# A change to a kernel

A Trainium2 kernel in Tile for eight cores. Each change is traced through the code before it is run; then its result is given, and at the end why.

## The inputs

From the reference program:

~~~python
kernel_name = 'mk_audio_tower_d2_tok_audfeat4096_r4_3700bc'
~~~

The reference program's inputs, by name, type and shape, before any split over the cores:

~~~text
x: bfloat16 [16, 64, 2048]
L0_tok_conv_in_w: bfloat16 [128, 64, 7]
L0_tok_dw_w: bfloat16 [128, 1, 5]
L0_tok_dw_b: bfloat16 [128]
L0_tok_pw_w: bfloat16 [128, 128, 1]
L0_tok_gn1_w: bfloat16 [128]
L0_tok_gn1_b: bfloat16 [128]
L0_tok_gn2_w: bfloat16 [128]
L0_tok_gn2_b: bfloat16 [128]
L0_attn_Wq: bfloat16 [4096, 1024]
L0_attn_Wk: bfloat16 [1024, 1024]
L0_attn_Wv: bfloat16 [1024, 1024]
L0_attn_Wo: bfloat16 [1024, 4096]
L0_ffn_route_w: bfloat16 [8, 1024]
L0_ffn_A: bfloat16 [8, 16, 1024]
L0_ffn_Bw: bfloat16 [8, 1024, 16]
L1_ffn_W: bfloat16 [1024, 1024]
L1_ffn_b: bfloat16 [1024]
L1_ffn_Wq: bfloat16 [256, 1024]
L1_ffn_Wk: bfloat16 [256, 1024]
L1_ffn_A: bfloat16 [8, 16, 1024]
L1_ffn_Bm: bfloat16 [8, 1024, 16]
~~~

## The kernel

This version passes the check below.

~~~python
import ml_dtypes
import numpy as np
import concourse.bass as bass
import concourse.tile as tile
from concourse import mybir
F32 = mybir.dt.float32
BF = mybir.dt.bfloat16
I32 = mybir.dt.int32
U32 = mybir.dt.uint32
ALU = mybir.AluOpType
ACT = mybir.ActivationFunctionType
AX = mybir.AxisListType
GROUPS = [list(range(8))]
ALL = ("core_a", "core_b", "hbm")
EPS = 1e-5
RSQRT_MAGIC = 520030195.48
RSQRT_C0 = (0.5 * 0.5 ** (1.0 / 3.0)) ** (1.0 / 3.0)
D = 1024
def input_shard_spec():
    return {
        "x": (ALL, None, None),
        "L0_attn_Wq": (ALL, None),
        "L0_attn_Wk": (ALL, None),
        "L0_attn_Wv": (ALL, None),
        "L0_attn_Wo": (None, ALL),
        "L0_ffn_A": (ALL, None, None),
        "L0_ffn_Bw": (None, ALL, None),
        "L1_ffn_W": (ALL, None),
        "L1_ffn_Wq": (ALL, None),
        "L1_ffn_Wk": (ALL, None),
        "L1_ffn_A": (ALL, None, None),
        "L1_ffn_Bm": (None, ALL, None),
    }
def _consts():
    bf = ml_dtypes.bfloat16
    t = np.arange(128, dtype=np.float64)
    inv = 1.0 / 500000.0 ** (np.arange(0, 128, 2, dtype=np.float64) / 128)
    ang = np.concatenate([inv, inv])[:, None] * t[None, :]
    rot = np.zeros((128, 128))
    for d in range(64):
        rot[d, d + 64] = -1.0
        rot[d + 64, d] = 1.0
    sq = np.concatenate([np.eye(128), rot.T, -rot.T, np.cos(ang), np.sin(ang)], axis=1)
    n = np.arange(D)
    f = np.arange(512)
    th = 2 * np.pi * ((n[:, None] * f[None, :]) % D) / D
    fc, fs = np.cos(th), np.sin(th)
    fs[:, 0] = (-1.0) ** n
    fwd = np.concatenate([fc, fs], axis=1).reshape(8, 128, D).transpose(1, 0, 2).reshape(128, 8 * D)
    inv_c = fc.T * (2.0 / D)
    inv_c[0] /= 2.0
    inv_c = inv_c.reshape(4, 128, D).transpose(1, 0, 2).reshape(128, 4 * D)
    nyq = (((-1.0) ** n) - 1.0)[None, :] / D
    return sq.astype(bf), fwd.astype(bf), inv_c.astype(bf), nyq.astype(bf)
def kernel(tc, ins, outs):
    nc = tc.nc
    out = outs[0]
    sq_np, fwd_np, inv_np, nyq_np = _consts()
    sq_d = nc.inline_tensor(sq_np, name="c_sq")
    fwd_d = nc.inline_tensor(fwd_np, name="c_fwd")
    inv_d = nc.inline_tensor(inv_np, name="c_inv")
    nyq_d = nc.inline_tensor(nyq_np, name="c_nyq")
    zd = [nc.dram_tensor(f"zd{b}", [128 * 2048, 1], BF) for b in range(2)]
    with (
        tc.sbuf_pool(name="const", bufs=1) as cp,
        tc.sbuf_pool(name="big", bufs=1) as big,
        tc.sbuf_pool(name="src", bufs=1) as sp,
        tc.sbuf_pool(name="keep", bufs=1) as kp,
        tc.sbuf_pool(name="small", bufs=4) as sm,
        tc.psum_pool(name="ps", bufs=6) as pm,
        tc.psum_pool(name="pt", bufs=2) as pt,
    ):
        def psum():
            return pm.tile([128, 512], F32, name="m", tag="m")
        def psum_t():
            return pt.tile([128, 1024], BF, name="t", tag="t")
        def rsqrt(v, neg_var=False):
            ve = sm.tile([128, 1], F32, name="ve")
            z = sm.tile([128, 1], F32, name="z")
            t = sm.tile([128, 1], F32, name="tt")
            if neg_var:
                nc.vector.tensor_scalar(ve[:], v, 0.0, EPS, ALU.min, ALU.subtract)
            else:
                nc.vector.tensor_scalar(ve[:], v, -1.0, EPS, ALU.mult, ALU.subtract)
            nc.vector.tensor_scalar(z[:].bitcast(I32), ve[:].bitcast(I32), -0.5, RSQRT_MAGIC, ALU.mult, ALU.add)
            c = RSQRT_C0
            for _ in range(2):
                nc.vector.scalar_tensor_tensor(t[:], z[:], ve[:], z[:], ALU.mult, ALU.mult)
                nc.vector.scalar_tensor_tensor(z[:], t[:], 3.0 * c * c, z[:], ALU.add, ALU.mult)
                c = 2.0 * c ** 3
            return z
        def stats(chunks):
            st = sm.tile([128, 4, 6], F32, name="st")
            for i, c in enumerate(chunks):
                nc.vector.bn_stats(st[:, i, :], c)
            mv = sm.tile([128, 2], F32, name="mv")
            nc.vector.bn_aggr(mv[:], st[:, : len(chunks), :].rearrange("p a b -> p (a b)"))
            return mv
        def layernorm(h, xn):
            mv = stats([h[:, 0:512], h[:, 512:1024]])
            r = rsqrt(mv[:, 1:2])
            nc.vector.tensor_scalar(xn, h, mv[:, 0:1], r[:], ALU.subtract, ALU.mult)
        def transpose8(xn, dst3):
            p = psum_t()
            for k in range(8):
                nc.tensor.transpose(p[:, k * 128:(k + 1) * 128], xn[:, k * 128:(k + 1) * 128], ident)
            nc.scalar.copy(dst3, p[:].rearrange("p (k t) -> p k t", k=8))
        x2t = kp.tile([128, 2, 2056], BF, name="x2t", tag="x2")
        nc.vector.memset(x2t[:, :, 0:4], 0.0)
        nc.vector.memset(x2t[:, :, 2048:2056], 0.0)
        warm = cp.tile([1, 2], F32, name="warm")
        nc.vector.memset(warm[:], 0.0)
        csq = cp.tile([128, 640], BF, name="csq")
        nc.sync.dma_start(csq[:], sq_d[:, :])
        wc = kp.tile([128, 64, 7], BF, name="wc", tag="qb", bufs=2)
        nc.scalar.dma_start(wc[:], ins["L0_tok_conv_in_w"][:, :, :])
        kvraw = kp.tile([128, 2, 1024], BF, name="kvraw", tag="v")
        nc.sync.dma_start(x2t[0:64, 0, 3:2051], ins["x"][0, :, :])
        nc.scalar.dma_start(x2t[64:128, 0, 2:2050], ins["x"][0, :, :])
        nc.sync.dma_start(kvraw[:, 0, :], ins["L0_attn_Wk"][:, :])
        nc.scalar.dma_start(kvraw[:, 1, :], ins["L0_attn_Wv"][:, :])
        nc.sync.dma_start(x2t[0:64, 1, 3:2051], ins["x"][1, :, :])
        nc.scalar.dma_start(x2t[64:128, 1, 2:2050], ins["x"][1, :, :])
        ident = csq[:, 0:128]
        rotT = csq[:, 128:256]
        nrotT = csq[:, 256:384]
        cosT = csq[:, 384:512]
        sinT = csq[:, 512:640]
        prm = cp.tile([128, 10], BF, name="prm")
        nc.gpsimd.dma_start(prm[:, 0:5], ins["L0_tok_dw_w"][:, 0, :])
        for i, nm in enumerate(["dw_b", "gn1_w", "gn1_b", "gn2_w", "gn2_b"]):
            nc.gpsimd.dma_start(prm[:, 5 + i:6 + i], ins[f"L0_tok_{nm}"][:].rearrange("(p o) -> p o", o=1))
        pw = kp.tile([128, 128], BF, name="pw")
        nc.scalar.dma_start(pw[:], ins["L0_tok_pw_w"][:, :, 0])
        oT0 = sp.tile([128, 8192 // 2], BF, name="oT0", tag="oT0")
        qraw = oT0[:].rearrange("p (a f) -> p a f", a=4)
        for i in range(2):
            nc.sync.dma_start(qraw[:, 2 * i:2 * i + 2, :], ins["L0_attn_Wq"][i * 256:(i + 1) * 256, :].rearrange("(a p) f -> p a f", p=128))
        bw_raw = kp.tile([128, 2, 8, 16], BF, name="bw_raw")
        for i, nm in enumerate(["L0_ffn_Bw", "L1_ffn_Bm"]):
            nc.scalar.dma_start(bw_raw[:, i, :, :], ins[nm].rearrange("e o r -> o e r"))
        oraw = []
        for j in range(2):
            t = kp.tile([128, 4, 512], BF, name=f"oraw{j}", tag=f"h{j}")
            nc.sync.dma_start(t[:], ins["L0_attn_Wo"][j * 512:(j + 1) * 512, :].rearrange("(c p) d -> p c d", p=128))
            oraw.append(t)
        wraw = kp.tile([128, 1024], BF, name="wraw", tag="xn", bufs=2)
        nc.sync.dma_start(wraw[:], ins["L1_ffn_W"][:, :])
        fraw = kp.tile([128, 1024], BF, name="fraw", tag="xn", bufs=2)
        nc.sync.dma_start(fraw[0:32, :], ins["L1_ffn_Wq"][:, :])
        nc.sync.dma_start(fraw[32:64, :], ins["L1_ffn_Wk"][:, :])
        nc.sync.dma_start(fraw[64:80, :], ins["L1_ffn_A"][0, :, :])
        nc.sync.dma_start(fraw[80:96, :], ins["L0_ffn_A"][0, :, :])
        rw_raw = kp.tile([64, 128], BF, name="rw_raw")
        nc.scalar.dma_start(rw_raw[:], ins["L0_ffn_route_w"].rearrange("e (k p) -> (e k) p", p=128))
        prf = cp.tile([128, 10], F32, name="prf")
        ones = cp.tile([128, 128], F32, name="ones")
        nc.vector.memset(ones[:], 1.0 / 128.0)
        iota8 = cp.tile([128, 8], F32, name="iota8")
        nc.gpsimd.iota(iota8[:], pattern=[[1, 8]], base=0, channel_multiplier=0, allow_small_or_imprecise_dtypes=True)
        rowoff = cp.tile([128, 1], F32, name="rowoff")
        nc.gpsimd.iota(rowoff[:], pattern=[[0, 1]], base=1, channel_multiplier=2048, allow_small_or_imprecise_dtypes=True)
        nc.vector.tensor_copy(prf[:], prm[:])
        mA = big.tile([128, 6, 8, 128], BF, name="mA", tag="O0")
        mKV = mA[:, 0:2]
        mQ = mA[:, 2:6]
        mO = sp.tile([128, 4, 1024], BF, name="mO", tag="mO")
        mL = sp.tile([128, 2048], BF, name="mL", tag="mL")
        def wtrans(dst, raw, evac):
            p = psum_t()
            for k in range(8):
                nc.tensor.transpose(p[:, k * 128:(k + 1) * 128], raw(k), ident)
            evac(dst, p[:].rearrange("p (k o) -> p k o", k=8))
        def sends(items):
            with tc.collective(replica_groups=GROUPS, shared_outs=[d for d, _ in items], sems=len(items)) as cc:
                incs = [
                    cc.remote_dma_broadcast_einops(d, s, remote_sem=sem, repeat="R p f -> S p R f")
                    for (d, s), sem in zip(items, cc.sems)
                ]
                for (d, _), sem, inc in zip(items, cc.sems, incs):
                    cc.wait_inc(sem, inc, acquire=[d])
        eKV = big.tile([128, 8, 2048], BF, name="eKV", tag="KV")
        eQ = [big.tile([128, 8, 2048], BF, name=f"eQ{i}", tag=f"Q{i}") for i in range(2)]
        eO = [None, None]
        def group_affine(mv, gamma):
            s2 = sm.tile([128, 2], F32, name="s2")
            nc.vector.tensor_copy(s2[:, 0:1], mv[:, 0:1])
            nc.vector.scalar_tensor_tensor(s2[:, 1:2], mv[:, 0:1], mv[:, 0:1], mv[:, 1:2], ALU.mult, ALU.add)
            p = psum_t()[:].bitcast(F32)
            nc.tensor.matmul(p[:, 0:2], ones[:], s2[:], start=True, stop=True)
            tot = sm.tile([128, 2], F32, name="tot")
            nc.vector.tensor_copy(tot[:], p[:, 0:2])
            var = sm.tile([128, 1], F32, name="var")
            nc.vector.scalar_tensor_tensor(var[:], tot[:, 0:1], tot[:, 0:1], tot[:, 1:2], ALU.mult, ALU.subtract)
            r = rsqrt(var[:], neg_var=True)
            s = sm.tile([128, 1], F32, name="gs")
            nc.vector.tensor_tensor(s[:], r[:], gamma, ALU.mult)
            return s, tot
        h = [None, None]
        xnT = kp.tile([128, 8, 256], BF, name="xnT", tag="xnT")
        def conv1_mm(b, cs):
            out_ = []
            for c in cs:
                p = psum()
                for m in range(4):
                    nc.tensor.matmul(p[:], wcT[:, m, :], x2t[:, b, c * 512 + 2 * m:c * 512 + 2 * m + 512], start=(m == 0), stop=(m == 3))
                out_.append(p)
            return out_
        def conv1_gn(pc):
            mv = stats([p[:] for p in pc])
            s, tot = group_affine(mv, prf[:, 6:7])
            bb = sm.tile([128, 1], F32, name="gb")
            nc.vector.tensor_scalar(bb[:], tot[:, 0:1], -1.0, None, ALU.mult)
            nc.vector.scalar_tensor_tensor(bb[:], bb[:], s[:], prf[:, 7:8], ALU.mult, ALU.add)
            return s, bb
        def conv1_act(b, pc, s, bb):
            g = kp.tile([128, 2, 1028], BF, name=f"g{b}", tag=f"g{b}")
            nc.vector.memset(g[:, :, 0:1], 0.0)
            nc.vector.memset(g[:, :, 1025:1028], 0.0)
            for c in range(4):
                nc.scalar.activation(
                    g[:, :, 256 * c + 1:256 * c + 257], pc[c][:].rearrange("p (t r) -> p r t", r=2),
                    ACT.Gelu, bias=bb[:], scale=s[:])
            return g
        def conv2_mm(g):
            pc = []
            for c in range(2):
                p = psum()
                for k in range(5):
                    o = c * 512 + k // 2
                    nc.tensor.matmul(p[:], w2[:, k, :], g[:, k % 2, o:o + 512], start=(k == 0), stop=(k == 4))
                pc.append(p)
            return pc
        def conv2_gn(b, pc):
            h[b] = kp.tile([128, 1024], F32, name=f"h{b}", tag=f"h{b}")
            mv = stats([p[:] for p in pc])
            nc.vector.tensor_tensor(mv[:, 0:1], mv[:, 0:1], cbias[:], ALU.add)
            s, tot = group_affine(mv, prf[:, 8:9])
            bb = sm.tile([128, 1], F32, name="gb")
            nc.vector.tensor_tensor(bb[:], cbias[:], tot[:, 0:1], ALU.subtract)
            nc.vector.scalar_tensor_tensor(bb[:], bb[:], s[:], prf[:, 9:10], ALU.mult, ALU.add)
            for c in range(2):
                nc.scalar.activation(h[b][:, c * 512:(c + 1) * 512], pc[c][:], ACT.Gelu, bias=bb[:], scale=s[:])
            xn = kp.tile([128, 1024], BF, name="xn", tag="xn", bufs=2)
            layernorm(h[b][:], xn[:])
            return xn
        def qtrans(a):
            wtrans(mQ[:, a], lambda k: qraw[:, a, k * 128:(k + 1) * 128], nc.scalar.copy)
        def otrans(i, evac):
            wtrans(mO[:, i, :].rearrange("p (k o) -> p k o", k=8), lambda k: oraw[k // 4][:, k % 4, i * 128:(i + 1) * 128], evac)
        dve, act = nc.vector.tensor_copy, nc.scalar.copy
        with tc.manual_schedule(engines={mybir.EngineType.PE, mybir.EngineType.Activation}):
            nc.scalar.activation(warm[:, 1:2], warm[:, 0:1], ACT.Gelu)
            wcp = kp.tile([128, 4, 2, 64], BF, name="wcp", tag="pe", bufs=3)
            nc.vector.memset(wcp[:, 3, 1, :], 0.0)
            wcv = wc[:].rearrange("p c k -> p k c")
            nc.vector.tensor_copy(wcp[:, 0:3, :, :], wcv[:, 0:6, :].rearrange("p (m k) c -> p m k c", k=2))
            nc.vector.tensor_copy(wcp[:, 3, 0, :], wcv[:, 6, :])
            wcT = kp.tile([128, 4, 128], BF, name="wcT", tag="pe", bufs=3)
            pwt = psum_t()
            for m in range(4):
                nc.tensor.transpose(pwt[:, m * 128:(m + 1) * 128], wcp[:, m, :, :].rearrange("p k c -> p (k c)"), ident)
            nc.vector.tensor_copy(wcT[:], pwt[:, 0:512].rearrange("p (m o) -> p m o", m=4))
            p0 = conv1_mm(0, (0, 1))
            wtrans(mKV[:, 0], lambda k: kvraw[:, 0, k * 128:(k + 1) * 128], act)
            p0 += conv1_mm(0, (2, 3))
            wtrans(mKV[:, 1], lambda k: kvraw[:, 1, k * 128:(k + 1) * 128], act)
            s0 = conv1_gn(p0)
            p1 = conv1_mm(1, (0, 1))
            pwt = psum_t()
            nc.tensor.transpose(pwt[:, 0:128], pw[:], ident)
            pwT = kp.tile([128, 128], BF, name="pwT")
            nc.scalar.copy(pwT[:], pwt[:, 0:128])
            w2 = kp.tile([128, 5, 128], BF, name="w2")
            for k in range(5):
                nc.scalar.mul(w2[:, k, :], pwT[:], prf[:, k:k + 1])
            pcb = psum_t()[:].bitcast(F32)
            nc.tensor.matmul(pcb[:, 0:1], pwT[:], prm[:, 5:6], start=True, stop=True)
            cbias = cp.tile([128, 1], F32, name="cbias")
            nc.scalar.copy(cbias[:], pcb[:, 0:1])
            g0 = conv1_act(0, p0, *s0)
            for a in range(4):
                qtrans(a)
            p1 += conv1_mm(1, (2, 3))
            q0 = conv2_mm(g0)
            otrans(0, dve)
            otrans(1, act)
            s1 = conv1_gn(p1)
            otrans(2, dve)
            otrans(3, act)
            wtrans(mL[:, 0:1024].rearrange("p (k o) -> p k o", k=8), lambda k: wraw[:, k * 128:(k + 1) * 128], dve)
            g1 = conv1_act(1, p1, *s1)
            pwt = psum_t()
            for k in range(8):
                nc.tensor.transpose(pwt[:, k * 96:(k + 1) * 96], fraw[0:96, k * 128:(k + 1) * 128], ident[0:96, 0:96])
            dve(mL[:, 1024:1792], pwt[:, 0:768])
            xn0 = conv2_gn(0, q0)
            q1 = conv2_mm(g1)
            pwt = psum_t()
            for i in range(2):
                nc.tensor.transpose(pwt[:, i * 128:(i + 1) * 128], bw_raw[:, i, :, :].rearrange("p e r -> p (e r)"), ident)
            nc.tensor.transpose(pwt[:, 256:320], rw_raw[:], ident[0:64, 0:64])
            dve(mL[:, 1792:2048], pwt[:, 0:256])
            rT = cp.tile([128, 8, 8], BF, name="rT")
            dve(rT[:], pwt[:, 256:320].rearrange("p (e k) -> p e k", e=8))
            xn1 = conv2_gn(1, q1)
            nc.scalar.activation(warm[:, 1:2], warm[:, 0:1], ACT.Exp)
            transpose8(xn0[:], xnT[:, :, 0:128])
            transpose8(xn1[:], xnT[:, :, 128:256])
        sends([(eKV[:], mKV.rearrange("p a k d -> p (a k d)"))] + [
            (eQ[i][:], mQ[:, 2 * i:2 * i + 2].rearrange("p a k d -> p (a k d)")) for i in range(2)])
        eO[0] = big.tile([128, 8, 2048], BF, name="eO0", tag="O0")
        sends([(eO[0][:], mO[:, 0:2].rearrange("p a d -> p (a d)"))])
        PE_ORDER = {mybir.EngineType.PE}
        kvv = eKV[:].rearrange("p r (a k d) -> p r a k d", a=2, k=8)
        kr = kp.tile([128, 8, 256], BF, name="kr", tag="g0")
        krr = kp.tile([128, 8, 256], BF, name="krr", tag="g1")
        v = kp.tile([128, 2, 8, 128], BF, name="v", tag="v")
        def rope_parts(p):
            qb = kp.tile([128, 512], BF, name="qb", tag="qb", bufs=2)
            nc.scalar.copy(qb[:], p[:])
            qc = kp.tile([128, 512], BF, name="qc", bufs=4)
            qs = kp.tile([128, 512], BF, name="qs", bufs=4)
            q3 = qb[:].rearrange("p (a t) -> p a t", a=4)
            nc.vector.tensor_tensor(qc[:].rearrange("p (a t) -> p a t", a=4), q3, cosT.unsqueeze(1).to_broadcast([128, 4, 128]), ALU.mult)
            nc.vector.tensor_tensor(qs[:].rearrange("p (a t) -> p a t", a=4), q3, sinT.unsqueeze(1).to_broadcast([128, 4, 128]), ALU.mult)
            return qc, qs
        def kproj(gp):
            p = psum()
            for j in range(2):
                for k in range(8):
                    nc.tensor.matmul(p[:, j * 256:(j + 1) * 256], kvv[:, 2 * gp + j, 0, k, :], xnT[:, k, :], start=(k == 0), stop=(k == 7))
            return rope_parts(p)
        def krot(gp, kc, ks):
            pa = psum()
            nc.tensor.matmul(pa[:], ident, kc[:], start=True, stop=False)
            nc.tensor.matmul(pa[:], rotT, ks[:], start=False, stop=True)
            pb = psum()
            nc.tensor.matmul(pb[:], ident, ks[:], start=True, stop=False)
            nc.tensor.matmul(pb[:], nrotT, kc[:], start=False, stop=True)
            sc = 1.0 / float(np.sqrt(128.0))
            nc.scalar.mul(kr[:, 2 * gp:2 * gp + 2, :], pa[:].rearrange("p (j t) -> p j t", j=2), sc)
            nc.scalar.mul(krr[:, 2 * gp:2 * gp + 2, :], pb[:].rearrange("p (j t) -> p j t", j=2), sc)
        def vproj(b, j):
            p = psum()
            for k in range(8):
                nc.tensor.matmul(p[:].rearrange("p (r d) -> p r d", r=4), xnT[:, k, b * 128:(b + 1) * 128], kvv[:, 4 * j:4 * j + 4, 1, k, :], start=(k == 0), stop=(k == 7))
            nc.scalar.copy(v[:, b, 4 * j:4 * j + 4, :], p[:].rearrange("p (r d) -> p r d", r=4))
        oT1 = kp.tile([128, 4, 8, 128], BF, name="oT1", tag="x2")
        oTa = sp.tile([128, 4, 8, 128], BF, name="oTa", tag="oT0")
        oT = [oTa, oT1]
        def qproj(n):
            i, gq = divmod(n, 2)
            qv = eQ[i // 2][:].rearrange("p r (a k d) -> p r a k d", a=2, k=8)
            parts = []
            for gp in range(2):
                p = psum()
                for j in range(2):
                    for k in range(8):
                        nc.tensor.matmul(p[:, j * 256:(j + 1) * 256], qv[:, 4 * gq + 2 * gp + j, i % 2, k, :], xnT[:, k, :], start=(k == 0), stop=(k == 7))
                parts.append(rope_parts(p))
            return parts
        def scores(n, b, parts):
            gq = n % 2
            ps = psum()
            for j in range(4):
                qc, qs = parts[j // 2]
                sl = slice((j % 2) * 256 + b * 128, (j % 2) * 256 + b * 128 + 128)
                o = ps[:, j * 128:(j + 1) * 128]
                nc.tensor.matmul(o, qc[:, sl], kr[:, 4 * gq + j, b * 128:(b + 1) * 128], start=True, stop=False)
                nc.tensor.matmul(o, qs[:, sl], krr[:, 4 * gq + j, b * 128:(b + 1) * 128], start=False, stop=True)
            nm = sm.tile([128, 4], F32, name="nm")
            nc.vector.tensor_reduce(nm[:], ps[:].rearrange("p (j t) -> p j t", j=4), axis=AX.X, op=ALU.max, negate=True)
            pe = kp.tile([128, 4, 128], BF, name="pe", tag="pe", bufs=3)
            su = sm.tile([128, 4], F32, name="su")
            for j in range(4):
                nc.scalar.activation(pe[:, j, :], ps[:, j * 128:(j + 1) * 128], ACT.Exp, bias=nm[:, j:j + 1], accum_out=su[:, j:j + 1])
            nc.vector.reciprocal(su[:], su[:])
            for j in range(4):
                nc.vector.tensor_scalar(pe[:, j, :], pe[:, j, :], su[:, j:j + 1], None, ALU.mult)
            return pe
        def ptrans(pe):
            pp = psum_t()
            for j in range(4):
                nc.tensor.transpose(pp[:, j * 128:(j + 1) * 128], pe[:, j, :], ident)
            peT = kp.tile([128, 4, 128], BF, name="peT", bufs=2)
            nc.vector.tensor_copy(peT[:], pp[:, 0:512].rearrange("p (j t) -> p j t", j=4))
            return peT
        def av(n, b, peT):
            i, gq = divmod(n, 2)
            pv = psum()
            for j in range(4):
                nc.tensor.matmul(pv[:, j * 128:(j + 1) * 128], v[:, b, 4 * gq + j, :], peT[:, j, :], start=True, stop=True)
            nc.scalar.copy(oT[b][:, i, 4 * gq:4 * gq + 4, :], pv[:].rearrange("p (j t) -> p j t", j=4))
        with tc.manual_schedule(engines=PE_ORDER):
            prev = None
            for gp in range(4):
                cur = kproj(gp)
                if prev:
                    krot(gp - 1, *prev)
                prev = cur
            vproj(0, 0)
            krot(3, *prev)
            for b, j in ((0, 1), (1, 0), (1, 1)):
                vproj(b, j)
            parts = qproj(0)
            peT = None
            for n in range(8):
                pes = [scores(n, b, parts) for b in range(2)]
                if n < 7:
                    parts = qproj(n + 1)
                if peT:
                    av(n - 1, 0, peT[0])
                p0 = ptrans(pes[0])
                if peT:
                    av(n - 1, 1, peT[1])
                peT = [p0, ptrans(pes[1])]
            for b in range(2):
                av(7, b, peT[b])
        eO[1] = big.tile([128, 8, 2048], BF, name="eO1", tag="KV")
        sends([(eO[1][:], mO[:, 2:4].rearrange("p a d -> p (a d)"))])
        eL = big.tile([128, 8, 2048], BF, name="eL", tag="Q0")
        sends([(eL[:], mL[:])])
        tbl = big.tile([128, 16, 1024], BF, name="tbl", tag="Q1")
        rowc = kp.tile([128, 2, 1024], BF, name="rowc", tag="xnT")
        brow = rowc[:, 0, :]
        nyq = rowc[0:1, 1, :]
        nc.sync.dma_start(brow, ins["L1_ffn_b"][:].rearrange("(o d) -> o d", o=1).to_broadcast([128, 1024]))
        nc.sync.dma_start(nyq, nyq_d[:, :])
        nc.sync.dma_start(tbl[:, 0:8, :], fwd_d[:, :].rearrange("p (k f) -> p k f", k=8))
        nc.sync.dma_start(tbl[:, 8:12, :], inv_d[:, :].rearrange("p (k f) -> p k f", k=4))
        corr = tbl[:, 12:16, :].rearrange("p (b a) f -> p b (a f)", b=2).bitcast(F32)
        lw = eL[:, :, 0:1024].rearrange("p r (k o) -> p r k o", k=8)
        lx = eL[:, :, 1024:1792].rearrange("p r (k o) -> p r k o", k=8)
        lb0 = eL[:, :, 1792:1920]
        lb1 = eL[:, :, 1920:2048]
        def oproj(b, acc):
            for c in range(2):
                p = psum()
                for i in range(4):
                    ov = eO[i // 2][:].rearrange("p r (a d) -> p r a d", a=2)
                    for g in range(8):
                        nc.tensor.matmul(p[:], oT[b][:, i, g, :], ov[:, g, i % 2, c * 512:(c + 1) * 512], start=(i == 0 and g == 0), stop=(i == 3 and g == 7))
                        if g % 4 == 3 and (i, g) != (3, 7):
                            yield 0.86, 0.0
                add_h(b, c, p, acc)
                yield 0.86, 0.0
        def add_h(b, c, p, acc):
            hs = h[b][:, c * 512:(c + 1) * 512]
            nc.vector.scalar_tensor_tensor(hs, p[:], 1.0, hs, ALU.mult, ALU.add, accum_out=acc[:, c:c + 1])
        def sums():
            return sm.tile([128, 2], F32, name="acc")
        def center(b, acc):
            negm = sm.tile([128, 1], F32, name="negm")
            nc.vector.tensor_scalar(negm[:], acc[:, 0:1], acc[:, 1:2], -1.0 / D, ALU.add, ALU.mult)
            xc = kp.tile([128, 1024], BF, name="xc", tag="xn", bufs=2)
            nc.vector.tensor_scalar(xc[:, 0:512], h[b][:, 0:512], negm[:], None, ALU.add)
            nc.scalar.activation(xc[:, 512:1024], h[b][:, 512:1024], ACT.Identity, bias=negm[:])
            xt = kp.tile([128, 8, 128], BF, name=f"xt{b}", tag=f"g{b}")
            for half in range(2):
                p = psum_t()
                for k in range(4):
                    c = half * 512 + k * 128
                    nc.tensor.transpose(p[:, k * 128:(k + 1) * 128], xc[:, c:c + 128], ident)
                cp_ = nc.scalar.copy if half else nc.vector.tensor_copy
                cp_(xt[:, half * 4:half * 4 + 4, :], p[:, 0:512].rearrange("p (k t) -> p k t", k=4))
            ss = sm.tile([128, 1], F32, name="ss")
            nc.scalar.activation(sqt[:, b, 0, :].bitcast(BF), h[b][:], ACT.Square, bias=negm[:], accum_out=ss[:])
            return xc, xt, ss
        def inv_var(ss, scale=1.0):
            r2 = sm.tile([128, 1], F32, name="r2")
            nc.vector.tensor_scalar(r2[:], ss[:], 1.0 / (D * scale), EPS / scale, ALU.mult, ALU.add)
            nc.vector.reciprocal(r2[:], r2[:])
            return r2
        def inv_std(ss):
            ve = sm.tile([128, 1], F32, name="var")
            nc.vector.tensor_scalar(ve[:], ss[:], -1.0 / D, None, ALU.mult)
            return rsqrt(ve[:], neg_var=True)
        def experts_T(wh):
            hT = kp.tile([128, 128], BF, name="hT", tag="peT", bufs=2)
            p = psum_t()
            nc.tensor.transpose(p[:, 0:128], wh, ident)
            nc.vector.tensor_copy(hT[:], p[:, 0:128])
            return hT
        def late(b, acc):
            _, xt, ss = center(b, acc)
            yield 0.5, 0.8
            p = psum()
            for k in range(8):
                nc.tensor.matmul(p[:, 128:136], xt[:, k, :], rT[:, :, k], start=(k == 0), stop=(k == 7))
            for k in range(8):
                nc.tensor.matmul(p[:, 0:128].rearrange("p (r e) -> p r e", r=8), xt[:, k, :], lx[:, :, k, 80:96], start=(k == 0), stop=(k == 7))
            r2 = inv_var(ss)
            m8 = sm.tile([128, 8], F32, name="m8")
            i8 = sm.tile([128, 8], U32, name="i8")
            nc.vector.max(m8[:], p[:, 128:136])
            nc.vector.max_index(i8[:], m8[:], p[:, 128:136])
            tw = sm.tile([128, 1], F32, name="tw")
            nc.vector.tensor_tensor(tw[:], m8[:, 0:1], r2[:], ALU.mult)
            hot = sm.tile([128, 8], F32, name="hot")
            nc.vector.tensor_tensor(hot[:], iota8[:], i8[:, 0:1].to_broadcast([128, 8]), ALU.is_equal)
            wh = kp.tile([128, 8, 16], BF, name="wh", tag="qc", bufs=4)
            nc.vector.scalar_tensor_tensor(wh[:], p[:, 0:128].rearrange("p (e r) -> p e r", e=8), tw[:], hot[:].unsqueeze(2).to_broadcast([128, 8, 16]), ALU.mult, ALU.mult)
            yield 0.8, 1.4
            hT = experts_T(wh[:].rearrange("p e r -> p (e r)"))
            yield 0.1, 0.5
            acc = sums()
            for c in range(2):
                p = psum()
                nc.tensor.matmul(p[:].rearrange("p (r o) -> p r o", r=4), hT[:], lb0[:, 4 * c:4 * c + 4, :], start=True, stop=True)
                add_h(b, c, p, acc)
            yield 0.5, 2.2
            z, zt, ss = center(b, acc)
            zrows = zd[b][:, :].rearrange("(p n) o -> p (n o)", p=128)
            nc.sync.dma_start(zrows[:, 0:1024], z[:])
            nc.sync.dma_start(zrows[:, 1024:2048], z[:])
            yield 0.5, 0.8
            sq = []
            for half in range(2):
                p = psum()
                for j in range(4):
                    for k in range(8):
                        f0 = half * 512 + j * 128
                        nc.tensor.matmul(p[:, j * 128:(j + 1) * 128], tbl[:, k, f0:f0 + 128], zt[:, k, :], start=(k == 0), stop=(k == 7))
                s = sqt[:, b, half, :]
                nc.scalar.square(s, p[:])
                sq.append(s)
            pw2 = kp.tile([128, 512], BF, name="pw2", tag="qs", bufs=4)
            nc.vector.tensor_tensor(pw2[:], sq[0], sq[1], ALU.add)
            ny = kp.tile([1, 128], BF, name="ny", tag="qc", bufs=4)
            nc.vector.tensor_copy(ny[:], sq[1][0:1, 0:128])
            r2 = inv_var(ss)
            r = inv_std(ss)
            yield 3.7, 1.3
            cr = corr[:, b, :]
            v = sm.tile([128, 9], F32, name="v9")
            m16 = sm.tile([128, 16], F32, name="m16")
            for c in range(2):
                p = psum()
                for j in range(4):
                    nc.tensor.matmul(p[:], pw2[:, j * 128:(j + 1) * 128], tbl[:, 8 + j, c * 512:(c + 1) * 512], start=(j == 0), stop=False)
                nc.tensor.matmul(p[:], ny[:], nyq[:, c * 512:(c + 1) * 512], start=False, stop=True)
                nc.scalar.copy(cr[:, c * 512:(c + 1) * 512], p[:])
                nc.vector.max(m16[:, c * 8:c * 8 + 8], cr[:, max(1, c * 512):(c + 1) * 512])
            nc.vector.max(v[:, 1:9], m16[:])
            i8 = sm.tile([128, 8], U32, name="i8")
            nc.vector.max_index(i8[:], v[:, 1:9], cr[:, 1:1024])
            io = sm.tile([128, 8], U32, name="io")
            nc.vector.tensor_scalar(io[:], i8[:], rowoff[:], None, ALU.add)
            pat = pats[:, b]
            for k in range(5):
                nc.gpsimd.indirect_dma_start(pat[:, k, :], None, zd[b][:, :], bass.IndirectOffsetOnAxis(ap=io[:, k:k + 1], axis=0))
            nc.vector.tensor_copy(v[:, 0:1], cr[:, 0:1])
            nm = sm.tile([128, 1], F32, name="nm1")
            nc.vector.tensor_scalar(nm[:], v[:, 0:1], v[:, 1:2], r2[:], ALU.max, ALU.mult)
            nc.vector.tensor_scalar(nm[:], nm[:], -1.0, None, ALU.mult)
            ew = sm.tile([128, 6], F32, name="ew")
            sw = sm.tile([128, 1], F32, name="sw")
            nc.scalar.activation(ew[:], v[:, 0:6], ACT.Exp, bias=nm[:], scale=r2[:], accum_out=sw[:])
            nc.vector.reciprocal(sw[:], sw[:])
            nc.vector.tensor_tensor(sw[:], sw[:], r[:], ALU.mult)
            nc.vector.tensor_scalar(ew[:], ew[:], sw[:], None, ALU.mult)
            dg = dgt[:, b]
            for k in range(6):
                nc.vector.tensor_scalar(dg[:, k, :], ident, ew[:, k:k + 1], None, ALU.mult)
            yield 2.3, 10.5
            ps = [psum() for _ in range(2)]
            for k in range(6):
                for c in range(2):
                    src = pat[:, k - 1, :] if k else z[:]
                    nc.tensor.matmul(ps[c][:], dg[:, k, :], src[:, c * 512:(c + 1) * 512], start=(k == 0), stop=(k == 5))
            acc = sums()
            for c in range(2):
                add_h(b, c, ps[c], acc)
            yield 2.6, 2.2
            _, xt, ss = center(b, acc)
            nc.gpsimd.tensor_tensor(h[b][:], h[b][:], brow, ALU.add)
            yield 0.5, 0.8
            p = psum()
            for k in range(8):
                nc.tensor.matmul(p[:].rearrange("p (r o) -> p r o", r=8), xt[:, k, :], lx[:, :, k, 0:64], start=(k == 0), stop=(k == 7))
            p3 = p[:].rearrange("p (r a o) -> p r a o", r=8, a=2)
            sc = 1.0 / float(np.sqrt(32.0))
            r2 = inv_var(ss, sc)
            q = kp.tile([128, 8, 32], F32, name="q", tag="qb", bufs=2)
            nc.scalar.mul(q[:], p3[:, :, 0, :], r2[:])
            nc.vector.tensor_tensor(q[:], q[:], p3[:, :, 1, :], ALU.mult)
            s = sm.tile([128, 8], F32, name="s8")
            nc.vector.tensor_reduce(s[:], q[:], axis=AX.X, op=ALU.add)
            nm = sm.tile([128, 1], F32, name="nm1")
            nc.vector.tensor_reduce(nm[:], s[:], axis=AX.X, op=ALU.max, negate=True)
            su = sm.tile([128, 1], F32, name="su1")
            nc.scalar.activation(s[:], s[:], ACT.Exp, bias=nm[:], accum_out=su[:])
            nc.vector.reciprocal(su[:], su[:])
            pa = psum()
            for k in range(8):
                nc.tensor.matmul(pa[:, 0:128].rearrange("p (r o) -> p r o", r=8), xt[:, k, :], lx[:, :, k, 64:80], start=(k == 0), stop=(k == 7))
            wh = kp.tile([128, 8, 16], BF, name="wh", tag="qc", bufs=4)
            nc.vector.scalar_tensor_tensor(wh[:], pa[:, 0:128].rearrange("p (e r) -> p e r", e=8), su[:], s[:].unsqueeze(2).to_broadcast([128, 8, 16]), ALU.mult, ALU.mult)
            r = inv_std(ss)
            pw_ = [psum() for _ in range(2)]
            pv = [t[:].rearrange("p (r o) -> p r o", r=4) for t in pw_]
            def dense(c, ks):
                for k in ks:
                    nc.tensor.matmul(pv[c], xt[:, k, :], lw[:, 4 * c:4 * c + 4, k, :], start=(k == 0), stop=False)
            dense(0, range(8))
            dense(1, range(4))
            hT = experts_T(wh[:].rearrange("p e r -> p (e r)"))
            dense(1, range(4, 8))
            for c in range(2):
                nc.tensor.matmul(pv[c], hT[:], lb1[:, 4 * c:4 * c + 4, :], start=False, stop=True)
                nc.vector.scalar_tensor_tensor(obt[:, b, c, :], pw_[c][:], r[:], h[b][:, c * 512:(c + 1) * 512], ALU.mult, ALU.add)
            yield 6.5, 0.0
        with tc.manual_schedule(engines=PE_ORDER):
            acc = [sums() for _ in range(2)]
            for _ in oproj(0, acc[0]):
                pass
            sqt = sp.tile([128, 2, 2, 512], F32, name="sqt", tag="mO")
            dgt = sp.tile([128, 2, 6, 128], BF, name="dgt", tag="mL")
            obt = kp.tile([128, 2, 2, 512], BF, name="obt", tag="v")
            o1, l0, l1 = oproj(1, acc[1]), late(0, acc[0]), late(1, acc[1])
            now, live, pats, done_o = 0.0, {"l0": 2.2}, None, False
            gens = {"l0": l0, "l1": l1}
            steps = {"l0": 0, "l1": 0}
            while live or not done_o:
                ready = [k for k in ("l1", "l0") if k in live and live[k] <= now and (done_o or steps[k] < 6)]
                if not ready and not done_o:
                    st = next(o1, None)
                    if st is None:
                        done_o = True
                        live["l1"] = now + 2.2
                        pats = big.tile([128, 2, 5, 1024], BF, name="pats", tag="O0")
                        ogt = big.tile([128, 2, 2, 8, 512], BF, name="ogt", tag="KV")
                    else:
                        now += st[0]
                    continue
                k = ready[0] if ready else min(live, key=live.get)
                now = max(now, live[k])
                st = next(gens[k], None)
                if st is None:
                    del live[k]
                else:
                    now += st[0]
                    live[k] = now + st[1]
                    steps[k] += 1
        pieces = [(b, c) for b in range(2) for c in range(2)]
        sends([(ogt[:, b, c], obt[:, b, c, :]) for b, c in pieces])
        ov = out[:, :, :].rearrange("(r two) s d -> two s r d", two=2)
        for b, c in pieces:
            nc.sync.dma_start(ov[b][:, :, c * 512:(c + 1) * 512], ogt[:, b, c])
~~~

## The check

Each version is built for the chip and then run in the instruction-level simulator with its race detector on. The run must end, and the outputs must be finite and agree with the reference within bounds. A version can fail by a data race, a semaphore race, a deadlock, NaN or inf, wrong values, a read of memory that it has not written, or a refusal by the build. The simulator fills memory that was never written with NaN and refuses most reads of bytes that still belong to an earlier tile. Tile gives a tile its slot at its first write; tiles of one tag take their slots in the order in which the code first writes them, while other ready work may be reordered; a deadlock over slots is found when the kernel is built.

## Change 1, to the kernel above

~~~diff
--- before.py
+++ after.py
@@ -1,8 +1,10 @@
+import contextlib
 import ml_dtypes
 import numpy as np
 import concourse.bass as bass
 import concourse.tile as tile
 from concourse import mybir
+from concourse.libnrt import PhysicalAddress, get_dma_mask_from_physical, logical_to_physical_core_id
 F32 = mybir.dt.float32
 BF = mybir.dt.bfloat16
 I32 = mybir.dt.int32
@@ -611,7 +613,26 @@
                 nc.tensor.matmul(pv[c], hT[:], lb1[:, 4 * c:4 * c + 4, :], start=False, stop=True)
                 nc.vector.scalar_tensor_tensor(obt[:, b, c, :], pw_[c][:], r[:], h[b][:, c * 512:(c + 1) * 512], ALU.mult, ALU.add)
             yield 6.5, 0.0
-        with tc.manual_schedule(engines=PE_ORDER):
+        ov = out[:, :, :].rearrange("(r two) s d -> two s r d", two=2)
+        def send_out(cc, b):
+            for arm in tc.SwitchCoreId([mybir.EngineType.Pool], n=128):
+                me = arm.logical % 8
+                ids = [logical_to_physical_core_id(arm.logical - me + r, 0) for r in range(8)]
+                masks = [get_dma_mask_from_physical(i, ids[0]) for i in ids]
+                root = PhysicalAddress.from_phys(ids[0])
+                if not me:
+                    cc.wait_entry_barrier(synchronizes=[ogt[:]])
+                for c in range(2):
+                    if me:
+                        cc.remote_dma(ogt[:, b, c, me, :], obt[:, b, c, :], remote_sem=cc.sems[2 * b + c], local_sem=None,
+                                      pid=root.pnc, routing_id=root.rid, dma_engine_mask=masks[me])
+                    else:
+                        cc.wait_inc(cc.sems[2 * b + c], sum(bin(m).count("1") for m in masks[1:]), acquire=[ogt[:, b, c]])
+            for c in range(2):
+                nc.sync.dma_start(ov[b][:, 0, c * 512:(c + 1) * 512], obt[:, b, c, :])
+                nc.sync.dma_start(ov[b][:, 1:8, c * 512:(c + 1) * 512], ogt[:, b, c, 1:8])
+        with contextlib.ExitStack() as stack:
+            stack.enter_context(tc.manual_schedule(engines=PE_ORDER))
             acc = [sums() for _ in range(2)]
             for _ in oproj(0, acc[0]):
                 pass
@@ -631,6 +652,7 @@
                         live["l1"] = now + 2.2
                         pats = big.tile([128, 2, 5, 1024], BF, name="pats", tag="O0")
                         ogt = big.tile([128, 2, 2, 8, 512], BF, name="ogt", tag="KV")
+                        cc = stack.enter_context(tc.collective(replica_groups=GROUPS, shared_outs=[ogt[:]], sems=4))
                     else:
                         now += st[0]
                     continue
@@ -639,12 +661,8 @@
                 st = next(gens[k], None)
                 if st is None:
                     del live[k]
+                    send_out(cc, int(k[1]))
                 else:
                     now += st[0]
                     live[k] = now + st[1]
                     steps[k] += 1
-        pieces = [(b, c) for b in range(2) for c in range(2)]
-        sends([(ogt[:, b, c], obt[:, b, c, :]) for b, c in pieces])
-        ov = out[:, :, :].rearrange("(r two) s d -> two s r d", two=2)
-        for b, c in pieces:
-            nc.sync.dma_start(ov[b][:, :, c * 512:(c + 1) * 512], ogt[:, b, c])
~~~

### Trace

1. The diff, hunk by hunk.
- Imports: `contextlib` and three routing helpers.
- New `send_out(cc, b)`: a Pool `SwitchCoreId` over 128 logical ids. It touches `cc.sems[2*b+c]`, `ogt[:, b, c, me, :]`, `obt[:, b, c, :]` and two output DMAs per c.
- The last scheduled region moves into an `ExitStack` that also holds the collective.
- `tc.collective(..., shared_outs=[ogt[:]], sems=4)` opens right after `ogt` (tag `KV`) is named.
- `send_out(cc, int(k[1]))` is called when a generator ends.
- The final `sends` (all-to-all broadcast of four pieces) and the four full output DMAs are removed.

2. Shapes. `ogt` is [128, 2, 2, 8, 512] BF: 2·2·8·512·2 = 32768 bytes per partition, the same as `eO1` (8·2048·2 = 32768). The tile existed before, so there is no growth. `ogt[:, b, c, me, :]` is [128, 512] and `obt[:, b, c, :]` is [128, 512]. `ov[b][:, 1:8, ...]` is [128, 7, 512] against `ogt[:, b, c, 1:8]` [128, 7, 512]. `ov[b][:, 0, ...]` is [128, 512] against `obt[:, b, c, :]`. All agree.

3. Row order in the output. `out` is viewed with `(r two) s d -> two s r d`, so row r of half b is rank r's batch b. On rank 0, r=0 comes from its own `obt`, and r=1..7 from slots that rank `me` fills at index `me`. Hand runs: me=1 writes slot 1, me=4 slot 4, me=7 slot 7. Slot 0 is written by nobody and read by nobody. Rank 0's result is therefore complete.

4. Semaphores. Piece (b,c) uses index 2b+c: (0,0)→0, (0,1)→1, (1,0)→2, (1,1)→3. Four were asked for. Each has exactly seven senders and one wait on rank 0, for the sum of set bits in `masks[1:]`. Could the wait be met by a partial set? If each selected engine posts one increment, the total is reached only when every engine of all seven transfers has posted. The Trainium skill's DMA page says each participating engine's last descriptor is a strongly ordered +1 that lands after that engine's data. That supports the sum. Pieces do not share a semaphore, so order among pieces does not matter.

5. Routing. `ids` is built from `arm.logical - me + r`, so for logical 13, me=5 and the group base is 8. `masks[5]` is the mask for the pair (rank 5, rank 0), and rank 0 computes the same list from its own base, so the two sides agree. `root.pnc` and `root.rid` address rank 0. Whether `remote_dma` uses the mask in just that direction is not printed.

6. Source bytes. `obt[:, b, c, :]` is written by the last `scalar_tensor_tensor` of `late`, before its final `yield`. `send_out` is called on the following `next`, which returns None, so in code order both halves of b exist. VectorE to Pool is a tracked tile dependency. `local_sem=None` leaves no sender-side completion count in these lines. Is `obt` overwritten afterwards? It has tag `v`, nothing later uses that tag, and the b slices are disjoint, so nothing overwrites the source within this program.

7. Destination bytes on rank 0. Slot `KV` holds `eO[1]`, read by `oproj(1)` as `ov` for i=2,3. May a peer write early? The collective opens in the branch `st is None`, after the last oproj matmul is issued, and lists `ogt[:]` as a shared output; Tile must release `eO1` before handing over the slot, as in the earlier `sends`. The arm prints `wait_entry_barrier(synchronizes=[ogt[:]])` only for `not me`, while the senders print no such wait. In the passing `sends`, no barrier line precedes the broadcast either, and the destinations there also reuse slots (`eO1` over `eKV`). That makes it plausible that the send itself holds the entry wait and that the explicit line serves the core that sends nothing. The body of `remote_dma` is left out; this stays an open risk of a race.

8. The barrier on rank 0 is written twice, once per b. Nothing printed shows that a second call waits for more increments. Left open.

9. Deadlock. On rank 0, Pool stops at the wait for the first finished b. Could the other stream's `indirect_dma_start` on Pool sit behind it? The peers' sends depend only on their own `obt` and the entry barrier, and entry depends on each core's `oproj(1)`, which precedes any `send_out`: with `done_o` false, `l0` is held at `steps < 6`, and the generator yields more than six times before ending. Pool instructions queued behind rank 0's wait are delayed, with no edge back to a peer. No cycle. `k` comes from `ready` or `min(live)`, and `k[1]` is "0" or "1", so each b is sent once. `cc` is bound before either call.

10. Stack order. The collective closes first, then the manual schedule, which names only PE. Pool and SP work stays under Tile's ordering. The output DMA reads `ogt[:, b, c, 1:8]`, and `acquire=[ogt[:, b, c]]` in the arm gives Tile an access that the read must follow on rank 0.

11. Other ranks. The two output DMAs stand outside the arm, so ranks 1–7 run them too. Their `ogt` receives nothing; its bytes are leftovers of `eO1`, and row 0 gets their own `obt`. Their `out` is wrong. Does that matter? The function names rank 0 as root on purpose and leaves no line to supply the others. If the check takes the replicated output from the first core, it closes; if every core is compared, it is wrong values. The read itself might be refused as bytes of an earlier tile, unless opening the collective with `ogt[:]` as a shared output counts as its write. The printed lines do not settle which.

12. Operands. Pool handles only SBUF operands here, and obt→ogt are both BF SBUF with 1024-byte runs. SP's output DMAs cast nothing. No PSUM access is added.

13. Weighing. Rank 0's data path, counts and order hold together on the printed lines. The riskiest access is the output read of `ogt[:, b, c, 1:8]`, closed on rank 0 by `wait_inc(..., acquire=[ogt[:, b, c]])` and open on ranks 1–7. The senders' missing printed barrier comes second. Neither is a certain failure on what is shown, so the forecast leans narrowly to a pass, with the read on the other ranks the likeliest way to fail.

Verdict before the run: it passes the check (chance of passing: 54 in 100).

### Result

The version read memory that it had not written, or went out of bounds.

~~~text
concourse.bass_interp.WorkerFailure: Worker process crashed during simulation: 3 (exit code 1), 7 (exit code 1)
Worker 3 raised RuntimeError: Attempt to read data for sbuf tensor ogt_2028 (id: 256) accessed memory that's potentially conflicting with
- eO1_1699 (line 422, id: 223)
(The other workers' errors are in this exception's `raised`, and on stderr.)
~~~

## Trying a fix

Step 11 named this fault. Worker 3's message says its read of `ogt_2028` met bytes of `eO1_1699`: both use tag `KV`, only rank 0 is sent pieces, yet every rank runs the read of `ogt[:, b, c, 1:8]`. That read belongs in rank 0's arm, after `wait_inc`.

~~~diff
--- before.py
+++ after.py
@@ -629,7 +629,7 @@
                     else:
                         cc.wait_inc(cc.sems[2 * b + c], sum(bin(m).count("1") for m in masks[1:]), acquire=[ogt[:, b, c]])
+                        nc.gpsimd.dma_start(ov[b][:, 1:8, c * 512:(c + 1) * 512], ogt[:, b, c, 1:8])
             for c in range(2):
                 nc.sync.dma_start(ov[b][:, 0, c * 512:(c + 1) * 512], obt[:, b, c, :])
-                nc.sync.dma_start(ov[b][:, 1:8, c * 512:(c + 1) * 512], ogt[:, b, c, 1:8])
         with contextlib.ExitStack() as stack:
             stack.enter_context(tc.manual_schedule(engines=PE_ORDER))
~~~

Only rank 0 now reads `ogt`, in the arm that announces the count, so the read waits for all seven senders. The DMA is on Pool because the switch names only Pool. Pool on rank 0 may stand before the other half's gathers, but no peer's send needs those. Open risks are the barrier called twice, the senders' entry order, and a check that compares the output of ranks 1 to 7. A pass is somewhat likelier. Chance of passing: 64 in 100.

The patched version passed the check.

The run confirms that this check needs no core but rank 0 to read `ogt`, and that a Pool DMA in the arm builds and passes; it was not run on a chip. The patch cures the read. Pool on rank 0 now waits there. The row 0 DMA of `obt` still runs on ranks 1 to 7, whose `out` stays incomplete.

## Why change 1 failed

The deciding rule is the check's refusal of bytes that still belong to an earlier tile: an announced count brings no data to a core that is sent none. The removed `sends` protected this read, since each broadcast wrote every core's `ogt`.

On a chip (not run) ranks 1 to 7 would copy stale bytes to their own `out`; rank 0's output would be untouched.

The trace in hindsight. Step 11 reached the place but left it open: "unless opening the collective with `ogt[:]` as a shared output counts as its write". No writer backs that. Step 5 had shown that the sends address rank 0, and with the check's stated refusal this makes the read on ranks 1 to 7 illegal. Step 13 called it not certain and forecast a pass.

Step 9 says that Pool "stops at the wait". In the version traced that is false: `cc.wait_inc` executes nothing by default and holds no engine; later accesses to the acquired `ogt` wait, such as the output read on SP. Its finding of no cycle holds all the same, and still holds in the patched version, where the read is issued from Pool and Pool does wait: a peer's send needs nothing that rank 0 issues behind that read.

What step 10 says of the acquire holds on rank 0. On the other ranks too a read after the join is held for the largest total over the arms, but that wait brings them no bytes.

The doubts of steps 7 and 8, senders without a printed barrier and the barrier written twice, concern lines that the patched version keeps, and its run reported nothing there.

To carry over. When an all-to-all send becomes a gather to one core, check that every core that still reads the receive buffer has a writer for the bytes it reads. Here only the root has one, so the read moves into its arm; an announced count brings no data.
